# A change to a kernel

A Trainium2 kernel in Tile for eight cores. Each change is traced through the code before it is run; then its result is given, and at the end why.

## The inputs

From the reference program:

~~~python
kernel_name = 'mk_vit_tower_cls_d1_tok_img256_r4_590122'
~~~

The reference program's inputs, by name, type and shape, before any split over the cores:

~~~text
x: bfloat16 [16, 64, 56, 56]
cls_tok: bfloat16 [1, 1, 64]
L0_tok_W1: bfloat16 [576, 64]
L0_tok_b1: bfloat16 [64]
L0_tok_W2: bfloat16 [64, 576]
L0_tok_b2: bfloat16 [576]
L0_tok_W3: bfloat16 [576, 64]
L0_tok_b3: bfloat16 [64]
L0_attn_w_norm1: bfloat16 [64]
L0_attn_w_qkv: bfloat16 [64, 192]
L0_attn_w_out: bfloat16 [64, 64]
L0_attn_b_out: bfloat16 [64]
L0_attn_w_norm2: bfloat16 [64]
L0_ffn_router_w1: bfloat16 [64, 32]
L0_ffn_router_b1: bfloat16 [32]
L0_ffn_router_w2: bfloat16 [32, 6]
L0_ffn_router_b2: bfloat16 [6]
L0_ffn_expert_w1: bfloat16 [6, 64, 64]
L0_ffn_expert_b1: bfloat16 [6, 64]
L0_ffn_expert_w2: bfloat16 [6, 64, 64]
L0_ffn_expert_b2: bfloat16 [6, 64]
L0_ffn_expert_w3: bfloat16 [6, 64, 64]
L0_ffn_expert_b3: bfloat16 [6, 64]
~~~

## The kernel

This version passes the check below. Parts that the changes do not touch are left out, as marked.

~~~python
from concourse import bass, mybir
from concourse.libnrt import (
    PhysicalAddress,
    get_dma_mask_from_physical,
    logical_to_physical_core_id,
)
dt = mybir.dt
A = mybir.AluOpType
F = mybir.ActivationFunctionType
AX = mybir.AxisListType
BF, FP = dt.bfloat16, dt.float32
EPS_N = 1e-6
EPS_LN = 1e-5
N_IMG = 2
CORES = 8
ACT_PAIRS = (2,)
MAGIC = float(0x5F3759DF)
# ... lines 18 to 25 stand in the diff
    ins = {k: v[tuple(slice(None) for _ in v.shape)] for k, v in ins.items()}
    x = ins["x"]
    V, S, P, G, SP = nc.vector, nc.scalar, nc.tensor, nc.gpsimd, nc.sync
    def bc(ap, shape):
        return ap.broadcast_to(shape)
    from contextlib import ExitStack
    with ExitStack() as st:
        pool = lambda name, bufs, **k: st.enter_context(tc.tile_pool(name=name, bufs=bufs, **k))
        cst = pool("cst", 1)
# ... lines 35 to 42 stand in the diff
        def pss(name, dtype=FP):
            return sm.tile([128, 512 if dtype == FP else 1024], dtype, name=name, tag="sm")
        At, Ct = [], []
        for i in range(N_IMG):
            a = img_p.tile([128, 56, 58], BF, name=f"A{i}")
            c = img_p.tile([128, 28, 58], BF, name=f"C{i}")
            G.memset(a[:, :, 0:1], 0.0)
            G.memset(a[:, :, 57:58], 0.0)
            G.memset(a[0:64, 0:1, :], 0.0)
            G.memset(c[:, :, 0:1], 0.0)
            G.memset(c[:, :, 57:58], 0.0)
            G.memset(c[64:128, 27:28, :], 0.0)
            At.append(a)
            Ct.append(c)
        W1, W2, W3 = ins["L0_tok_W1"], ins["L0_tok_W2"], ins["L0_tok_W3"]
# ... lines 58 to 61 left out
        w3a = cst.tile([128, 3, 128], BF, name="w3a")
        w3c = cst.tile([128, 3, 2, 128], BF, name="w3c")
        V.memset(w1c[:], 0.0)
        V.memset(w3c[:], 0.0)
        SP.dma_start(out=w1a[0:64], in_=W1v[:, 0:3, :])
        SP.dma_start(out=w1a[64:128], in_=W1v[:, 3:6, :])
        SP.dma_start(out=w1c[0:64, :, 0, :], in_=W1v[:, 6:9, :])
        SP.dma_start(out=w1c[64:128, :, 1, :], in_=W1v[:, 6:9, :])
# ... lines 70 to 80 left out
        SP.dma_start(out=w2n[0:64], in_=W2)
        SP.dma_start(out=w2n[64:128], in_=W2)
        bb = cst.tile([128, 16], BF, name="bb")
        V.memset(bb[:], 0.0)
        b2v = ins["L0_tok_b2"].rearrange("(c k) -> c k", k=9)
        SP.dma_start(out=bb[0:64, 0:3], in_=b2v[:, 0:3])
        SP.dma_start(out=bb[64:128, 0:3], in_=b2v[:, 3:6])
        SP.dma_start(out=bb[0:64, 3:6], in_=b2v[:, 6:9])
        SP.dma_start(out=bb[64:128, 3:6], in_=b2v[:, 6:9])
        b1v = ins["L0_tok_b1"].unsqueeze(1)
        SP.dma_start(out=bb[0:64, 6:7], in_=b1v)
        SP.dma_start(out=bb[64:128, 6:7], in_=b1v)
        eb1 = ins["L0_ffn_expert_b1"].rearrange("(a two) f -> (two f) a", two=2)
        eb2 = ins["L0_ffn_expert_b2"].rearrange("(a two) f -> (two f) a", two=2)
# ... lines 95 to 102 stand in the diff
        load_img(0, 14, 28)
        load_img(0, 42, 56)
        bf = cst.tile([128, 16], FP, name="bf")
        V.tensor_copy(bf[:], bb[:])
        negb2 = cst.tile([128, 3], FP, name="negb2")
        V.tensor_scalar(negb2[:], bf[:, 10:13], -1.0, None, A.mult)
        w2a = cst.tile([128, 3, 2, 64], BF, name="w2a")
# ... lines 110 to 116 left out
        SP.dma_start(out=w3a[0:64, :, 0:64], in_=W3v[:, 0:3, :])
        SP.dma_start(out=w3a[64:128, :, 0:64], in_=W3v[:, 3:6, :])
        SP.dma_start(out=w3c[0:64, :, 0, 0:64], in_=W3v[:, 6:9, :])
        SP.dma_start(out=w3c[64:128, :, 1, 0:64], in_=W3v[:, 6:9, :])
        rows = cst.tile([1, 2, 64], BF, name="rows")
        SP.dma_start(out=rows[:, 0, :], in_=ins["L0_tok_b3"].unsqueeze(0))
        SP.dma_start(out=rows[:, 1, :], in_=ins["cls_tok"][0])
        def centre(dst, src, shape, name):
            m = cst.tile(shape[:-1], FP, name=name)
            V.tensor_reduce(m[:], src, AX.X, A.add)
            V.tensor_scalar(m[:], m[:], -1.0 / 64, None, A.mult)
            V.tensor_tensor(dst, src, bc(m[:].unsqueeze(len(shape) - 1), shape), A.add)
        centre(w3a[:, :, 64:128], w3a[:, :, 0:64], [128, 3, 64], "m3a")
        for h in range(2):
            centre(w3c[:, :, h, 64:128], w3c[:, :, h, 0:64], [128, 3, 64], f"m3c{h}")
        rc = cst.tile([1, 2, 64], BF, name="rc")
        centre(rc[:], rows[:], [1, 2, 64], "mrow")
        b3row = cst.tile([1, 4, 2, 64], BF, name="b3row")
        V.tensor_copy(b3row[:, :, 0, :], bc(rows[:, 0:1, :], [1, 4, 64]))
        V.tensor_copy(b3row[:, :, 1, :], bc(rc[:, 0:1, :], [1, 4, 64]))
        clsrow = cst.tile([1, 2, 64], BF, name="clsrow")
        V.tensor_copy(clsrow[:, 0, :], rows[:, 1, :])
        V.tensor_copy(clsrow[:, 1, :], rc[:, 1, :])
        ones = cst.tile([1, 512], BF, name="ones")
        V.memset(ones[:], 1.0)
        one_l = cst.tile([1, 128], BF, name="one_l")
        V.memset(one_l[:], 1.0)
        V.memset(one_l[:, 64:65], 0.0)
        hot = cst.tile([1, 128], BF, name="hot")
        V.memset(hot[:], 0.0)
        V.memset(hot[:, 64:65], 1.0)
        cvec = cst.tile([128, 3], FP, name="cvec")
# ... lines 149 to 151 left out
        ident = cst.tile([128, 128], BF, name="ident")
# ... lines 153 to 166 left out
        SP.dma_start(out=wqkv[0:64], in_=ins["L0_attn_w_qkv"])
        SP.dma_start(out=wqkv[64:128], in_=ins["L0_attn_w_qkv"])
        wqs = cst.tile([128, 192], BF, name="wqs")
        V.tensor_scalar(wqs[:], wqkv[:], bf[:, 14:15], None, A.mult)
        wq = cst.tile([128, 128], BF, name="wq")
        wkk = cst.tile([128, 128], BF, name="wkk")
        wo = cst.tile([128, 128], BF, name="wo")
        for t, c0 in ((wq, 0), (wkk, 64)):
            V.memset(t[:], 0.0)
            V.tensor_copy(t[0:64, 0:64], wqs[0:64, c0 : c0 + 64])
            V.tensor_copy(t[64:128, 64:128], wqs[64:128, c0 : c0 + 64])
        V.memset(wo[:], 0.0)
        SP.dma_start(out=wo[0:64, 0:64], in_=ins["L0_attn_w_out"])
        SP.dma_start(out=wo[64:128, 64:128], in_=ins["L0_attn_w_out"])
# ... lines 181 to 186 left out
        SP.dma_start(out=borow1[:], in_=ins["L0_attn_b_out"].unsqueeze(0))
        borow = cst.tile([1, 8, 64], BF, name="borow")
        V.tensor_copy(borow[:], bc(borow1[:].unsqueeze(1), [1, 8, 64]))
        w2rep = cst.tile([128, 64], BF, name="w2rep")
        SP.dma_start(out=w2rep[:], in_=ins["L0_attn_w_norm2"].partition_broadcast(128))
# ... lines 192 to 194 left out
        V.memset(ew2[:], 0.0)
        w1e = ins["L0_ffn_expert_w1"].rearrange("e d h -> d e h")
        w2e = ins["L0_ffn_expert_w2"].rearrange("(a two) h f -> two h a f", two=2)
        for h in range(2):
            r = slice(64 * h, 64 * h + 64)
            SP.dma_start(out=ew1n[r, 0:384].rearrange("p (e h) -> p e h", h=64), in_=w1e)
# ... lines 201 to 210 stand in the diff
        V.tensor_copy(br2[:], bc(br1[:].unsqueeze(1), [1, 6, 6]))
        eb3 = cst.tile([6, 64], BF, name="eb3")
        SP.dma_start(out=eb3[:], in_=ins["L0_ffn_expert_b3"])
        cm = cst.tile([128, 128], BF, name="cm")
        V.memset(cm[:], 0.0)
        V.memset(cm[0:64, 0:64], -1.0 / 64)
        V.memset(cm[64:128, 64:128], -1.0 / 64)
        V.tensor_tensor(cm[:], cm[:], ident[:], A.add)
        pc = pss("pc")
        P.matmul(pc[:, 0:416], cm[:], ew1n[:], start=True, stop=True)
        ew1 = cst.tile([128, 384], BF, name="ew1")
        V.tensor_copy(ew1[:], pc[:, 0:384])
        rw1 = cst.tile([128, 2, 32], BF, name="rw1")
        V.memset(rw1[:], 0.0)
        V.tensor_copy(rw1[0:64, 0, :], pc[0:64, 384:416])
        V.tensor_copy(rw1[64:128, 1, :], pc[64:128, 384:416])
        b2l = cst.tile([128, 3, 6], BF, name="b2l")
        V.memset(b2l[:], 0.0)
        for a in range(3):
            if a in ACT_PAIRS:
                continue
            V.tensor_copy(b2l[0:64, a, 2 * a : 2 * a + 1], bb[0:64, 10 + a : 11 + a])
            V.tensor_copy(b2l[64:128, a, 2 * a + 1 : 2 * a + 2], bb[64:128, 10 + a : 11 + a])
        pb = pss("pb")
# ... lines 235 to 237 left out
        V.tensor_tensor(b3p[:], pb[0:6, 0:64], eb3[:], A.add)
        bmat = {}
        for n in (6, 2):
            nh = n // 2
            rsel = cst.tile([6, 6 * n], BF, name=f"rsel{n}")
            G.memset(rsel[:], 1.0)
            G.affine_select(rsel[:], rsel[:], [[1, 6 * n]], A.is_ge, 0.0, base=0, channel_multiplier=-n)
            G.affine_select(rsel[:], rsel[:], [[-1, 6 * n]], A.is_ge, 0.0, base=n - 1, channel_multiplier=n)
            pr = pss("pr")
            P.matmul(pr[0 : 6 * n, 0:64], rsel[:], b3p[:], start=True, stop=True)
            mk = cst.tile([6 * n, n], FP, name=f"mk{n}")
            V.tensor_reduce(
                mk[:], ident[0 : 6 * n, 0 : 6 * n].rearrange("p (e k) -> p k e", e=6), AX.X, A.add
# ... lines 251 to 253 left out
            b = cst.tile([6 * n, nh, 2, 64], BF, name=f"bmat{n}")
            for h in range(2):
                V.tensor_tensor(
                    b[:, :, h, :],
                    bc(rep[:].unsqueeze(1), [6 * n, nh, 64]),
                    bc(mk[:, h * nh : (h + 1) * nh].unsqueeze(2), [6 * n, nh, 64]),
                    A.mult,
                )
# ... lines 262 to 270 stand in the diff
        lh = img_p.tile([128, 2, 64], BF, name="lh")
        kvm = [img_p.tile([128, 144], BF, name=f"kvm{i}") for i in range(N_IMG)]
        onec = cst.tile([128, 1], BF, name="onec")
        V.memset(onec[:], 1.0)
        def rsqrt(xv, shape, name):
            y = wk2.tile(shape, FP, name=name + "y")
            a = wk2.tile(shape, FP, name=name + "a")
            V.tensor_scalar(y[:].bitcast(dt.int32), xv.bitcast(dt.int32), -0.5, MAGIC, A.mult, A.add)
            for _ in range(2):
                G.tensor_tensor(a[:], y[:], y[:], A.mult)
                G.tensor_tensor(a[:], a[:], xv, A.mult)
# ... lines 282 to 306 stand in the diff
                                stop=False,
                            )
# ... lines 309 to 322 stand in the diff
                        for h in range(2):
                            P.matmul(
                                sp[h][:, cc, 0:392],
                                w2a[64 * h : 64 * h + 64, j, :, :].rearrange("p a b -> p (a b)"),
                                h1[64 * h : 64 * h + 64, cc, :],
                                start=True,
                                stop=True,
                            )
                    for h in range(2):
                        s = wk3.tile([128, 14, 56], BF, name="sg")
                        S.activation(
                            s[:].rearrange("p (a b) c -> p a (b c)", a=2),
                            sp[h][:, :, 0:392],
                            F.Sigmoid,
                            bias=bf[:, j : j + 1],
                        )
                        t0 = 1568 * h + 784 * d
                        V.tensor_tensor(
                            prodA[i][j][:, t0 : t0 + 784].rearrange("p (a b) -> p a b", b=56),
                            a[:, 28 * h + 14 * d : 28 * h + 14 * d + 14, j : j + 56],
                            s[:],
                            A.mult,
                        )
                for j in range(3):
                    sp = psb("spc")
                    for cc in range(2):
                        P.matmul(sp[:, cc, 0:392], w2c[:, j, :], h1[:, cc, :], start=True, stop=True)
                    s = wk3.tile([128, 14, 56], BF, name="sg")
                    S.activation(
                        s[:].rearrange("p (a b) c -> p a (b c)", a=2),
                        sp[:, :, 0:392],
                        F.Sigmoid,
                        bias=bf[:, 3 + j : 4 + j],
                    )
                    V.tensor_tensor(
                        prodC[i][j][:, 784 * d : 784 * d + 784].rearrange("p (a b) -> p a b", b=56),
                        c[:, 14 * d : 14 * d + 14, j : j + 56],
                        s[:],
# ... lines 361 to 414 stand in the diff
            kt = img_p.tile([128, 1664], BF, name=f"kk{i}", tag=f"pc{i}0")
            qt = img_p.tile([128, 1664], BF, name=f"qq{i}", tag=f"pc{i}1")
# ... lines 417 to 450 stand in the diff
                np_ = 65 if t == 24 else 128
                P.matmul(gp[0:64, 0:64], xn[i][0:np_, t, :], kk[i][0:np_, t, :], start=t == 0, stop=t == 24)
            for t in range(25):
                np_ = 65 if t == 24 else 128
                P.matmul(gp[64:65, 0:64], onec[0:np_, :], kk[i][0:np_, t, :], start=t == 0, stop=t == 24)
            gt = wk2.tile([65, 2, 64], BF, name="gt")
            V.tensor_copy(gt[:], bc(gp[0:65, 0:64].unsqueeze(1), [65, 2, 64]))
            kps = pss("kps")
            P.matmul(kps[:, 0:144], flat(gt), flat(wv), start=True, stop=True)
            V.tensor_tensor(
                kvm[i][:, 0:128].rearrange("p (a b) -> p a b", a=2),
                kps[:, 0:144].rearrange("p (a b) -> p a b", a=2)[:, :, 0:64],
                kvmask[:, :, 0:64],
                A.mult,
            )
            V.tensor_tensor(
                kvm[i][:, 128:144].rearrange("p (a b) -> p a b", a=2),
                kps[:, 0:144].rearrange("p (a b) -> p a b", a=2)[:, :, 64:72],
# ... lines 469 to 558 stand in the diff
            nw = 128 * nh
            m = ns * n
            tp = pss("tpf", BF)
            tpv = tp[:].rearrange("p (a b) -> p a b", b=128)
            for a in range(ns * nh):
# ... lines 564 to 580 stand in the diff
            c = lambda k: r1[:, :, k]
            cb = lambda k: bc(r1[:, :, k : k + 1], [128, m, 6])
            ex = T("ex", [128, m, 6])
            e2 = T("e2", [128, m, 6])
            mk1 = T("mk1", [128, m, 6])
            mk2 = T("mk2", [128, m, 6])
            V.tensor_reduce(c(0), lg, AX.X, A.max)
            V.tensor_tensor(ex[:], lg, cb(0), A.subtract)
            S.activation(ex[:], ex[:], F.Exp)
            V.tensor_reduce(c(1), ex[:], AX.X, A.add)
            V.reciprocal(c(1), c(1))
            V.tensor_scalar(mk1[:], ex[:], 1.0, None, A.is_ge)
            V.scalar_tensor_tensor(e2[:], mk1[:], -2.0, ex[:], A.mult, A.add)
            V.tensor_reduce(c(2), e2[:], AX.X, A.max)
            V.tensor_tensor(mk2[:], e2[:], cb(2), A.is_ge)
            V.scalar_tensor_tensor(c(3), c(2), -1.0, c(1), A.add, A.mult)
            S.activation(c(4), c(3), F.Exp)
            V.tensor_scalar(c(5), c(4), 1.0, None, A.add)
            V.reciprocal(c(5), c(5))
            V.tensor_tensor(c(6), c(4), c(5), A.mult)
            G.tensor_tensor(mk1[:], mk1[:], cb(5), A.mult)
            G.tensor_tensor(mk2[:], mk2[:], cb(6), A.mult)
            wt = wk2.tile([6 * n, 2, 128], BF, name=f"wt{n}")
            wp = pss("wp", BF)
            for s_ in range(ns):
                w = T(f"w{s_}", [128, 6, 2, nh], BF)
                G.tensor_tensor(
                    w[:].rearrange("p e h i -> p i h e"),
                    mk1[:, n * s_ : n * s_ + n].rearrange("p (i h) e -> p i h e", h=2),
                    mk2[:, n * s_ : n * s_ + n].rearrange("p (i h) e -> p i h e", h=2),
                    A.add,
# ... lines 612 to 618 left out
            for s_ in range(ns):
                wb = img_p.tile([128, 3136], BF, name=f"wb{n}", tag=f"pa{par}{s_}")
                wb = wb[:, 0 : 3 * n * 128].rearrange("p (a k) -> p a k", a=3)
# ... lines 622 to 626 left out
        def moe(n, s_, ft, wt, wb, hs):
            nh = n // 2
            nw = 128 * nh
            h2s = []
            for a in range(3):
                z1 = psb("z1")
                for h in range(2):
                    P.matmul(
                        z1[:, h, 0:nw],
                        ew1[64 * h : 64 * h + 64, 128 * a : 128 * a + 128],
                        ft[64 * h : 64 * h + 64, s_, 0:nw],
                        start=True,
                        stop=True,
                    )
                hm = wk2.tile([128, 2, 384], BF, name="hm")
                S.activation(hm[:, :, 0:nw], z1[:, :, 0:nw], F.Relu, bias=bf[:, 7 + a : 8 + a])
                z2 = psb("z2")
                for h in range(2):
                    P.matmul(z2[:, h, 0:nw], ew2[:, a, :], hm[:, h, 0:nw], start=True, stop=True)
                h2 = wk2.tile([128, 2, 384], BF, name=f"h2{a}")
                wv_ = wb[s_][:, a, :].rearrange("p (h k) -> p h k", h=2)
                if a in ACT_PAIRS:
                    hr = wk2.tile([128, 2, 384], BF, name="hr")
                    S.activation(hr[:, :, 0:nw], z2[:, :, 0:nw], F.Relu, bias=bf[:, 10 + a : 11 + a])
                    G.tensor_tensor(h2[:, :, 0:nw], hr[:, :, 0:nw], wv_, A.mult)
                else:
                    V.scalar_tensor_tensor(h2[:, :, 0:nw], z2[:, :, 0:nw], negb2[:, a : a + 1], wv_, A.max, A.mult)
                h2s.append(h2)
            op = pss("op")
            P.matmul(op[:, 0 : 64 * n], wt[:, s_, :], bmat[n][:].rearrange("p a b c -> p (a b c)"), start=True, stop=False)
            P.matmul(op[:, 0 : 64 * n], ident[:], hs.rearrange("p a b -> p (a b)"), start=False, stop=False)
            for t in range(n):
                for a in range(3):
                    P.matmul(
                        op[:, 64 * t : 64 * t + 64],
                        h2s[a][:, t % 2, 128 * (t // 2) : 128 * (t // 2) + 128],
                        ew3[:, a, :],
                        start=False,
                        stop=a == 2 and t == n - 1,
                    )
            og = wk2.tile([128, 384], BF, name="og")
            S.copy(og[:, 0 : 64 * n], op[:, 0 : 64 * n])
            return og
# ... lines 670 to 674 left out
        cc = st.enter_context(tc.collective(replica_groups=groups, shared_outs=[l[:] for l in land], sems=9))
        def store_own(og, c):
            if c < 8:
                tk, _ = tile_tokens(6 * (c % 4))
# ... lines 679 to 688 left out
        def store_peers(c):
            if c < 8:
                tk, _ = tile_tokens(6 * (c % 4))
                dst = out[:, 1 + tk : 1 + tk + 768, :].rearrange("(r i) t d -> i r (t d)", i=2)[c // 4]
                SP.dma_start(out=dst[1:8], in_=land[c][:].rearrange("r t d -> r (t d)"))
# ... lines 694 to 699 left out
        def gather(c, og):
            n = 6 if c < 8 else 2
            src = og[:, 0 : 64 * n]
            for arm in tc.SwitchCoreId([mybir.EngineType.Pool, mybir.EngineType.SP], n=128):
                me = arm.logical % CORES
                root = arm.logical - me
                rp = logical_to_physical_core_id(root, arm.node_id_4, trn_type="TRN2")
                if me == 0:
                    if c == 0:
                        cc.wait_entry_barrier(synchronizes=[l[:] for l in land])
                    total = 0
                    for r in range(1, CORES):
                        ph = logical_to_physical_core_id(root + r, arm.node_id_4, trn_type="TRN2")
                        total += bin(get_dma_mask_from_physical(ph, rp)).count("1")
                    cc.wait_inc(cc.sems[c], total, acquire=[land[c][:]])
                    store_own(og, c)
                    store_peers(c)
                else:
                    pa = PhysicalAddress.from_phys(rp, node_id=arm.node_id_4)
                    cc.remote_dma(
                        land[c][me - 1].rearrange("(t p) d -> p t d", p=128),
                        src.rearrange("p (t d) -> p t d", d=64),
                        remote_sem=cc.sems[c],
                        pid=pa.pnc,
# ... lines 724 to 753 stand in the diff
~~~

## The check

Each version is built for the chip and then run in the instruction-level simulator with its race detector on. The run must end, and the outputs must be finite and agree with the reference within bounds. A version can fail by a data race, a semaphore race, a deadlock, NaN or inf, wrong values, a read of memory that it has not written, or a refusal by the build. The simulator fills memory that was never written with NaN and refuses most reads of bytes that still belong to an earlier tile. Tile gives a tile its slot at its first write; tiles of one tag take their slots in the order in which the code first writes them, while other ready work may be reordered; a deadlock over slots is found when the kernel is built.

## Change 1, to the kernel above

~~~diff
--- before.py
+++ after.py
@@ -18,8 +18,9 @@
 def input_shard_spec():
     return {"x": (("core_a", "core_b", "hbm"), None, None, None)}
 def tile_tokens(t):
-    half = t // 12
-    return 1568 * half + 128 * (t - 12 * half), half
+    quarter, k = divmod(t, 6)
+    half, d = quarter % 2, quarter // 2
+    return 1568 * half + 768 * d + 128 * k, half
 def kernel(tc, ins, outs):
     nc = tc.nc
     out = outs[0]
@@ -35,8 +36,8 @@
         img_p = pool("img", 1)
         wk2 = pool("wk2", 2)
         wk3 = pool("wk3", 3)
-        big = pool("big", 3, space=bass.MemoryType.PSUM)
-        sm = pool("sm", 2, space=bass.MemoryType.PSUM)
+        big = pool("big", 2, space=bass.MemoryType.PSUM)
+        sm = pool("sm", 4, space=bass.MemoryType.PSUM)
         dram = pool("dram", 2, space=bass.MemoryType.DRAM)
         def psb(name):
             return big.tile([128, 2, 512], FP, name=name, tag="big")
@@ -95,8 +96,8 @@
         SP.dma_start(out=bb[:, 7:10], in_=eb1)
         SP.dma_start(out=bb[:, 10:13], in_=eb2)
         rb1 = ins["L0_ffn_router_b1"].unsqueeze(1)
-        SP.dma_start(out=bb[0:32, 13:14], in_=rb1)
-        SP.dma_start(out=bb[32:64, 13:14], in_=rb1)
+        for k in range(4):
+            SP.dma_start(out=bb[32 * k : 32 * k + 32, 13:14], in_=rb1)
         wn1 = ins["L0_attn_w_norm1"].unsqueeze(1)
         SP.dma_start(out=bb[0:64, 14:15], in_=wn1)
         SP.dma_start(out=bb[64:128, 14:15], in_=wn1)
@@ -201,10 +202,10 @@
             SP.dma_start(out=ew1n[r, 384:416], in_=ins["L0_ffn_router_w1"])
             SP.dma_start(out=ew2[r, :, r], in_=w2e[h])
         SP.dma_start(out=ew3[:], in_=ins["L0_ffn_expert_w3"].rearrange("(a two) f o -> (two f) a o", two=2))
-        rw2 = cst.tile([64, 2, 6], BF, name="rw2")
+        rw2 = cst.tile([128, 2, 6], BF, name="rw2")
         V.memset(rw2[:], 0.0)
-        SP.dma_start(out=rw2[0:32, 0, :], in_=ins["L0_ffn_router_w2"])
-        SP.dma_start(out=rw2[32:64, 1, :], in_=ins["L0_ffn_router_w2"])
+        for k in range(4):
+            SP.dma_start(out=rw2[32 * k : 32 * k + 32, k % 2, :], in_=ins["L0_ffn_router_w2"])
         br1 = cst.tile([1, 6], BF, name="br1")
         SP.dma_start(out=br1[:], in_=ins["L0_ffn_router_b2"].unsqueeze(0))
         br2 = cst.tile([1, 6, 6], BF, name="br2")
@@ -262,9 +263,9 @@
             bmat[n] = b
         prodA = [[img_p.tile([128, 3136], BF, name=f"pa{i}{j}") for j in range(3)] for i in range(N_IMG)]
         prodC = [[img_p.tile([128, 1664], BF, name=f"pc{i}{j}") for j in range(3)] for i in range(N_IMG)]
-        hsb = [img_p.tile([128, 25, 64], BF, name=f"h{i}") for i in range(N_IMG)]
-        xn = [img_p.tile([128, 25, 64], BF, name=f"xn{i}") for i in range(N_IMG)]
-        xl = [img_p.tile([128, 25, 64], BF, name=f"xl{i}") for i in range(N_IMG)]
+        hh = [img_p.tile([128, 25, 128], BF, name=f"h{i}") for i in range(N_IMG)]
+        xn = [img_p.tile([128, 25, 64], BF, name="xn0")]
+        xl = [img_p.tile([128, 25, 64], BF, name="xl0")]
         kk, qq = {}, {}
         xt = [img_p.tile([128, 13, 128], BF, name=f"xt{i}") for i in range(N_IMG)]
         lf = img_p.tile([128, 2, 64], BF, name="lf")
@@ -282,25 +283,20 @@
                 G.tensor_scalar(a[:], a[:], -0.5, 1.5, A.mult, A.add)
                 G.tensor_tensor(y[:], y[:], a[:], A.mult)
             return y
-        def rowsum(dst, src, n, folds, name):
-            w = 64
-            for k in range(folds):
-                w //= 2
-                nm = 7 if n <= 7 else 13
-                t = wk2.tile([128, nm, w], FP, name=f"fold{nm}_{w}")
-                G.tensor_tensor(t[:, 0:n, :], src[:, :, 0:w], src[:, :, w : 2 * w], A.add)
-                src = t[:, 0:n, :]
-            V.tensor_reduce(dst, src, AX.X, A.add)
-        def tok(i):
+        def fold(dst, src):
+            w = src.shape[-1] // 2
+            G.tensor_tensor(dst, src[:, :, 0:w], src[:, :, w : 2 * w], A.add)
+        def tok(i, d):
             a, c = At[i], Ct[i]
-            for d in range(2):
-                hp = psb("h1p")
+            if True:
+                h1 = wk2.tile([128, 2, 392], BF, name="h1")
                 for cc in range(2):
+                    hp = pss("h1p")
                     y = 14 * d + 7 * cc
                     for j in range(3):
                         for h in range(2):
                             P.matmul(
-                                hp[64 * h : 64 * h + 64, cc, 0:392],
+                                hp[64 * h : 64 * h + 64, 0:392],
                                 w1a[:, j, :],
                                 a[:, 28 * h + y : 28 * h + y + 7, j : j + 56],
                                 start=j == 0,
@@ -309,14 +305,13 @@
                     for j in range(3):
                         for h in range(2):
                             P.matmul(
-                                hp[64 * h : 64 * h + 64, cc, 0:392],
+                                hp[64 * h : 64 * h + 64, 0:392],
                                 w1c[:, j, h, :],
                                 c[:, y : y + 7, j : j + 56],
                                 start=False,
                                 stop=j == 2,
                             )
-                h1 = wk2.tile([128, 2, 392], BF, name="h1")
-                V.tensor_scalar(h1[:], hp[:, :, 0:392], bf[:, 6:7], 0.0, A.add, A.max)
+                    V.tensor_scalar(h1[:, cc, :], hp[:, 0:392], bf[:, 6:7], 0.0, A.add, A.max)
                 for j in range(3):
                     sp = [psb("sp0"), psb("sp1")]
                     for cc in range(2):
@@ -361,54 +356,63 @@
                         A.mult,
                     )
         def p2(i, g):
-            n = 7 if g == 3 else 6
-            tiles = list(range(6 * g, 6 * g + 6))
-            ts = slice(6 * g, 6 * g + n)
-            if g == 3:
-                ts = slice(18, 25)
-            hb = psb("hb")
-            hv = hb[:].rearrange("p b (t f) -> p (b t) f", f=128)
-            P.matmul(hb[:, 0, :], ones[:, 0:128], b3row[:].rearrange("p a b c -> p (a b c)"), start=True, stop=False)
-            P.matmul(hb[:, 1, 0:256], ones[:, 0:128], b3row[:, 0:2].rearrange("p a b c -> p (a b c)"), start=True, stop=False)
-            for s_, t in enumerate(tiles):
-                tk, half = tile_tokens(t)
-                for j in range(3):
-                    P.matmul(hv[:, s_, :], prodA[i][j][:, tk : tk + 128], w3a[:, j, :], start=False, stop=False)
-                pos = tk - 1568 * half
-                for j in range(3):
-                    P.matmul(hv[:, s_, :], prodC[i][j][:, pos : pos + 128], w3c[:, j, half, :], start=False, stop=j == 2 and s_ in (3, 5))
-            if n == 7:
-                P.matmul(hv[:, 6, :], one_l[:], b3row[:, 0].rearrange("p b c -> p (b c)"), start=True, stop=False)
+            n = 12 + g
+            t0 = 12 * g
+            ts = slice(t0, t0 + n)
+            for b0 in range(t0, t0 + 12, 4):
+                hb = pss("hb")
+                hv = hb[:].rearrange("p (t f) -> p t f", f=128)
+                P.matmul(hb[:], ones[:, 0:128], b3row[:].rearrange("p a b c -> p (a b c)"), start=True, stop=False)
+                for s_ in range(4):
+                    tk, half = tile_tokens(b0 + s_)
+                    for j in range(3):
+                        P.matmul(hv[:, s_, :], prodA[i][j][:, tk : tk + 128], w3a[:, j, :], start=False, stop=False)
+                    pos = tk - 1568 * half
+                    for j in range(3):
+                        P.matmul(
+                            hv[:, s_, :],
+                            prodC[i][j][:, pos : pos + 128],
+                            w3c[:, j, half, :],
+                            start=False,
+                            stop=j == 2 and s_ == 3,
+                        )
+                V.tensor_copy(hh[i][:, b0 : b0 + 4, :], hv)
+            if g:
+                hb = pss("hl")
+                hv = hb[:, 0:128]
+                P.matmul(hv, one_l[:], b3row[:, 0].rearrange("p b c -> p (b c)"), start=True, stop=False)
                 for h in range(2):
                     for j in range(3):
                         tk = 1568 * h + 1536
-                        P.matmul(hv[32 * h : 32 * h + 32, 6, :], prodA[i][j][:, tk : tk + 32], w3a[:, j, :], start=False, stop=False)
+                        P.matmul(hv[32 * h : 32 * h + 32, :], prodA[i][j][:, tk : tk + 32], w3a[:, j, :], start=False, stop=False)
                     for j in range(3):
-                        P.matmul(hv[32 * h : 32 * h + 32, 6, :], prodC[i][j][:, 1536:1568], w3c[:, j, h, :], start=False, stop=False)
-                P.matmul(hv[:, 6, :], hot[:], clsrow[:].rearrange("p b c -> p (b c)"), start=False, stop=True)
-            V.tensor_copy(hsb[i][:, ts, :], hv[:, 0:n, 0:64])
-            sq = wk2.tile([128, 7, 64], BF, name="sq")
-            sq = sq[:, 0:n, :]
-            S.activation(sq, hv[:, 0:n, 64:128], F.Square)
-            v = wk2.tile([128, n], FP, name=f"v{n}")
-            rowsum(v[:], sq, n, 2, "fa")
+                        P.matmul(hv[32 * h : 32 * h + 32, :], prodC[i][j][:, 1536:1568], w3c[:, j, h, :], start=False, stop=False)
+                P.matmul(hv, hot[:], clsrow[:].rearrange("p b c -> p (b c)"), start=False, stop=True)
+                V.tensor_copy(hh[i][:, 24, :], hv)
+            hc = hh[i][:, ts, 64:128]
+            sq = wk2.tile([128, 13, 64], BF, name="sq")
+            S.activation(sq[:, 0:n, :], hc, F.Square)
+            f1 = wk2.tile([128, 13, 32], FP, name="f1")
+            fold(f1[:, 0:n, :], sq[:, 0:n, :])
+            v = wk2.tile([128, 13], FP, name="v")
+            V.tensor_reduce(v[:, 0:n], f1[:, 0:n, :], AX.X, A.add)
             vv = wk2.tile([128, 2, n], FP, name=f"vv{n}")
-            V.tensor_scalar(vv[:, 0, :], v[:], (1 + EPS_N) / 64, EPS_N * EPS_LN, A.mult, A.add)
-            V.tensor_scalar(vv[:, 1, :], v[:], 1.0 / 64, EPS_LN, A.mult, A.add)
+            V.tensor_scalar(vv[:, 0, :], v[:, 0:n], (1 + EPS_N) / 64, EPS_N * EPS_LN, A.mult, A.add)
+            V.tensor_scalar(vv[:, 1, :], v[:, 0:n], 1.0 / 64, EPS_LN, A.mult, A.add)
             rr = rsqrt(vv[:], [128, 2, n], f"r{n}")
-            V.tensor_tensor(xn[i][:, ts, :], hv[:, 0:n, 64:128], bc(rr[:, 0, :].unsqueeze(2), [128, n, 64]), A.mult)
+            V.tensor_tensor(xn[i][:, ts, :], hc, bc(rr[:, 0, :].unsqueeze(2), [128, n, 64]), A.mult)
             ra = wk2.tile([128, n], FP, name=f"ra{n}")
             G.tensor_tensor(ra[:], vv[:, 0, :], rr[:, 0, :], A.mult)
             G.tensor_tensor(ra[:], ra[:], rr[:, 1, :], A.mult)
+            tp = pss("tp", BF)
+            tpv = tp[:].rearrange("p (a b) -> p a b", b=128)
+            for a in range(6):
+                P.transpose(tpv[:, a, :], xn[i][:, t0 + 2 * a : t0 + 2 * a + 2, :].rearrange("p a b -> p (a b)"), ident[:])
+            if g:
+                P.transpose(tpv[0:64, 6, :], xn[i][:, 24, :], ident[:])
+                V.tensor_copy(xt[i][0:64, 12, :], tpv[0:64, 6, :])
+            V.tensor_copy(xt[i][:, 6 * g : 6 * g + 6, :], tpv[:, 0:6, :])
             G.tensor_tensor(xl[i][:, ts, :], xn[i][:, ts, :], bc(ra[:].unsqueeze(2), [128, n, 64]), A.mult)
-            tp = pss("tp", BF)
-            tpv = tp[:, 0:512].rearrange("p (a b) -> p a b", b=128)
-            for a in range(3):
-                P.transpose(tpv[:, a, :], xn[i][:, 6 * g + 2 * a : 6 * g + 2 * a + 2, :].rearrange("p a b -> p (a b)"), ident[:])
-            V.tensor_copy(xt[i][:, 3 * g : 3 * g + 3, :], tpv[:, 0:3, :])
-            if n == 7:
-                P.transpose(tpv[0:64, 3, :], xn[i][:, 24, :], ident[:])
-                V.tensor_copy(xt[i][0:64, 12, :], tpv[0:64, 3, :])
         def flat(t):
             return t[:].rearrange("p a b -> p (a b)")
         def p2b(i):
@@ -417,34 +421,29 @@
             kk[i] = kt[:, 0:1600].rearrange("p (t f) -> p t f", f=64)
             qq[i] = qt[:].rearrange("p (a b) -> p a b", b=128)
             def elu1(dst, ps, w):
-                e = wk2.tile([128, 1024], BF, name="e")
+                e = wk3.tile([128, 512], BF, name="e")
                 S.activation(e[:, 0:w], ps[:, 0:w], F.Exp, bias=cvec[:, 2:3])
                 V.scalar_tensor_tensor(dst, e[:, 0:w], 1.0, ps[:, 0:w], A.min, A.max)
-            for p0, np_ in ((0, 7), (7, 6)):
-                kb = psb("kb")
-                kf = flat(kb)
-                w = 64 * (2 * np_ - (p0 + np_ == 13))
-                P.matmul(kf[:, 0:512], ones[:, 0:128], ones[:, 0:512], start=True, stop=False)
-                P.matmul(kf[:, 512:w], ones[:, 0:128], ones[:, 0 : w - 512], start=True, stop=False)
-                for a in range(np_):
-                    last = a == 3 or a == np_ - 1
-                    if p0 + a < 12:
-                        P.matmul(kf[:, 128 * a : 128 * a + 128], xt[i][:, p0 + a, :], wkk[:], start=False, stop=last)
-                    else:
-                        P.matmul(kf[:, 128 * a : 128 * a + 64], xt[i][0:64, 12, :], wkk[0:64, 0:64], start=False, stop=last)
-                elu1(kk[i][:, 2 * p0 : 2 * p0 + w // 64, :].rearrange("p a b -> p (a b)"), kf, w)
-            for p0, np_ in ((0, 8), (8, 5)):
-                qb = psb("qb")
-                qf = flat(qb)
-                for c0 in range(0, np_, 4):
-                    c1 = min(c0 + 4, np_)
-                    cols = slice(128 * c0, 128 * c1)
-                    P.matmul(qf[:, cols], ones[:, 0:128], ones[:, 0 : 128 * (c1 - c0)], start=True, stop=False)
-                    if p0 + c1 <= 12:
-                        P.matmul(qf[:, cols], wq[:], xt[i][:, p0 + c0 : p0 + c1, :].rearrange("p a b -> p (a b)"), start=False, stop=True)
-                    else:
-                        P.matmul(qf[:, cols], wq[0:64, :], xt[i][0:64, 12, :], start=False, stop=True)
-                elu1(qq[i][:, p0 : p0 + np_, :].rearrange("p a b -> p (a b)"), qf, 128 * np_)
+            kf_ = kt[:]
+            for p0 in (0, 4, 8):
+                kb = pss("kb")
+                P.matmul(kb[:], ones[:, 0:128], ones[:, 0:512], start=True, stop=False)
+                for a in range(4):
+                    P.matmul(kb[:, 128 * a : 128 * a + 128], xt[i][:, p0 + a, :], wkk[:], start=False, stop=a == 3)
+                elu1(kf_[:, 128 * p0 : 128 * p0 + 512], kb, 512)
+            for p0 in (0, 4, 8):
+                qb = pss("qb")
+                P.matmul(qb[:], ones[:, 0:128], ones[:, 0:512], start=True, stop=False)
+                P.matmul(qb[:], wq[:], xt[i][:, p0 : p0 + 4, :].rearrange("p a b -> p (a b)"), start=False, stop=True)
+                elu1(qt[:, 128 * p0 : 128 * p0 + 512], qb, 512)
+            lb = pss("lb")
+            P.matmul(lb[:, 0:192], ones[:, 0:128], ones[:, 0:192], start=True, stop=False)
+            P.matmul(lb[:, 0:64], xt[i][0:64, 12, :], wkk[0:64, 0:64], start=False, stop=False)
+            P.matmul(lb[:, 64:192], wq[0:64, :], xt[i][0:64, 12, :], start=False, stop=True)
+            e = wk2.tile([128, 192], BF, name="el")
+            S.activation(e[:], lb[:, 0:192], F.Exp, bias=cvec[:, 2:3])
+            V.scalar_tensor_tensor(kf_[:, 1536:1600], e[:, 0:64], 1.0, lb[:, 0:64], A.min, A.max)
+            V.scalar_tensor_tensor(qt[:, 1536:1664], e[:, 64:192], 1.0, lb[:, 64:192], A.min, A.max)
         def kv(i):
             gp = pss("gp")
             for t in range(25):
@@ -469,90 +468,102 @@
                 kvmask[:, :, 64:72],
                 A.mult,
             )
-        def p3a(i, g):
-            n = 12 + g
-            npair = 6
-            ts = slice(12 * g, 12 * g + n)
-            p0 = 6 * g
-            nd = psb("nd")
-            nf = flat(nd)
-            dn = pss("dn")
-            for a in range(npair):
-                P.matmul(nf[:, 128 * a : 128 * a + 128], qq[i][:, p0 + a, :], kvm[i][:, 0:128], start=True, stop=True)
-                P.matmul(dn[:, 16 * a : 16 * a + 16], qq[i][:, p0 + a, :], kvm[i][:, 128:144], start=True, stop=True)
-            if n == 13:
-                P.matmul(nf[:, 768:832], qq[i][0:64, 12, :], kvm[i][0:64, 0:64], start=True, stop=True)
-                P.matmul(dn[:, 96:104], qq[i][0:64, 12, :], kvm[i][0:64, 128:136], start=True, stop=True)
-            z = wk2.tile([128, 8 * n], FP, name=f"z{n}")
-            V.tensor_scalar(z[:], dn[:, 0 : 8 * n], EPS_N, None, A.add)
-            V.reciprocal(z[:], z[:])
-            o = wk2.tile([128, 13, 64], BF, name="o")
-            V.tensor_tensor(
-                flat(o)[:, 0 : 64 * n].rearrange("p (t d) -> p t d", d=8),
-                nf[:, 0 : 64 * n].rearrange("p (t d) -> p t d", d=8),
-                bc(z[:].unsqueeze(2), [128, 8 * n, 8]),
-                A.mult,
-            )
-            tp = pss("tpo", BF)
-            tpv = tp[:].rearrange("p (a b) -> p a b", b=128)
-            ot = wk2.tile([128, 7, 128], BF, name="ot")
-            for a in range(npair):
-                P.transpose(tpv[:, a, :], o[:, 2 * a : 2 * a + 2, :].rearrange("p a b -> p (a b)"), ident[:])
-            if n == 13:
-                P.transpose(tpv[0:64, 6, :], o[:, 12, :], ident[:])
-                S.copy(ot[0:64, 6, :], tpv[0:64, 6, :])
-            S.copy(ot[:, 0:6, :], tpv[:, 0:6, :])
-            w = 64 * n
-            xlf = xl[i][:, ts, :].rearrange("p a b -> p (a b)")
-            hsf = hsb[i][:, ts, :].rearrange("p a b -> p (a b)")
+        def p3a(i, subs):
+            t0 = subs[0][0]
+            n = sum(m for _, m in subs)
             bof = borow[:].rearrange("p a b -> p (a b)")
-            def h1_passes(hf, more):
-                for c0, c1 in ((0, 512), (512, w)):
-                    P.matmul(hf[:, c0:c1], ones[:, 0:128], bof[:, 0 : c1 - c0], start=True, stop=False)
-                    for a in range(c0 // 128, min(c1 // 128, 6)):
-                        P.matmul(hf[:, 128 * a : 128 * a + 128], ot[:, a, :], wo[:], start=False, stop=False)
-                    if n == 13 and c0 == 512:
-                        P.matmul(hf[:, 768:832], ot[0:64, 6, :], wo[0:64, 0:64], start=False, stop=False)
-                    adds = [xlf] + more
-                    for k, m in enumerate(adds):
-                        P.matmul(hf[:, c0:c1], ident[:], m[:, c0:c1], start=False, stop=k == len(adds) - 1)
-            def view(hf):
-                return hf[:, 0:w].rearrange("p (t f) -> p t f", f=64)
-            hf = flat(psb("h1b"))
-            h1_passes(hf, [])
-            hv = view(hf)
-            sq = wk2.tile([128, 13, 64], BF, name="sqb")
-            sq = sq[:, 0:n, :]
-            S.activation(sq, hv, F.Square)
+            h1s = wk2.tile([128, 13, 64], BF, name="h1s")
+            f1 = wk2.tile([128, 13, 32], FP, name="f1")
+            z = wk2.tile([128, 13, 8], FP, name="z")
+            ots = []
+            for u, m in subs:
+                p0, d0 = u // 2, u - t0
+                nd = pss("nd")
+                for a in range(3):
+                    P.matmul(nd[:, 144 * a : 144 * a + 144], qq[i][:, p0 + a, :], kvm[i][:], start=True, stop=True)
+                if m == 7:
+                    P.matmul(nd[:, 432:496], qq[i][0:64, 12, :], kvm[i][0:64, 0:64], start=True, stop=True)
+                    P.matmul(nd[:, 496:504], qq[i][0:64, 12, :], kvm[i][0:64, 128:136], start=True, stop=True)
+                nv = nd[:, 0:432].rearrange("p (a b) -> p a b", b=144)
+                V.tensor_scalar(
+                    z[:, d0 : d0 + 6, :].rearrange("p (a b) c -> p a (b c)", b=2), nv[:, :, 128:144], EPS_N, None, A.add
+                )
+                if m == 7:
+                    V.tensor_scalar(z[:, d0 + 6, :], nd[:, 496:504], EPS_N, None, A.add)
+                V.reciprocal(z[:, d0 : d0 + m, :], z[:, d0 : d0 + m, :])
+                o = wk3.tile([128, 7, 64], BF, name="o")
+                V.tensor_tensor(
+                    o[:, 0:6, :].rearrange("p (a b) (c d) -> p a (b c) d", b=2, d=8),
+                    nv[:, :, 0:128].rearrange("p a (c d) -> p a c d", d=8),
+                    bc(z[:, d0 : d0 + 6, :].rearrange("p (a b) c -> p a (b c)", b=2).unsqueeze(3), [128, 3, 16, 8]),
+                    A.mult,
+                )
+                if m == 7:
+                    V.tensor_tensor(
+                        o[:, 6, :].rearrange("p (c d) -> p c d", d=8),
+                        nd[:, 432:496].rearrange("p (c d) -> p c d", d=8),
+                        bc(z[:, d0 + 6, :].unsqueeze(2), [128, 8, 8]),
+                        A.mult,
+                    )
+                tp = pss("tpo", BF)
+                tpv = tp[:].rearrange("p (a b) -> p a b", b=128)
+                ot = wk3.tile([128, 4, 128], BF, name="ot")
+                for a in range(3):
+                    P.transpose(tpv[:, a, :], o[:, 2 * a : 2 * a + 2, :].rearrange("p a b -> p (a b)"), ident[:])
+                if m == 7:
+                    P.transpose(tpv[0:64, 3, :], o[:, 6, :], ident[:])
+                    S.copy(ot[0:64, 3, :], tpv[0:64, 3, :])
+                S.copy(ot[:, 0:3, :], tpv[:, 0:3, :])
+                w = 64 * m
+                hb = pss("h1b")
+                P.matmul(hb[:, 0:w], ones[:, 0:128], bof[:, 0:w], start=True, stop=False)
+                for a in range(3):
+                    P.matmul(hb[:, 128 * a : 128 * a + 128], ot[:, a, :], wo[:], start=False, stop=False)
+                if m == 7:
+                    P.matmul(hb[:, 384:448], ot[0:64, 3, :], wo[0:64, 0:64], start=False, stop=False)
+                P.matmul(hb[:, 0:w], ident[:], xl[i][:, u : u + m, :].rearrange("p a b -> p (a b)"), start=False, stop=True)
+                hs = h1s[:, d0 : d0 + m, :]
+                S.copy(hs, hb[:, 0:w].rearrange("p (t f) -> p t f", f=64))
+                sq = wk2.tile([128, 7, 64], FP, name="sqb")
+                G.tensor_tensor(sq[:, 0:m, :], hs, hs, A.mult)
+                fold(f1[:, d0 : d0 + m, :], sq[:, 0:m, :])
             ms = wk2.tile([128, n], FP, name=f"ms{n}")
-            rowsum(ms[:], sq, n, 1, "fb")
+            V.tensor_reduce(ms[:], f1[:, 0:n, :], AX.X, A.add)
             V.tensor_scalar(ms[:], ms[:], 1.0 / 64, EPS_N, A.mult, A.add)
             rs = rsqrt(ms[:], [128, n], f"s{n}")
-            tt = wk2.tile([128, 13, 64], BF, name="tt")
-            V.tensor_tensor(tt[:, 0:n, :], hv, bc(rs[:].unsqueeze(2), [128, n, 64]), A.mult)
-            t2 = wk2.tile([128, 13, 64], BF, name="t2")
-            G.tensor_tensor(t2[:, 0:n, :], tt[:, 0:n, :], bc(w2rep[:].unsqueeze(1), [128, n, 64]), A.mult)
-            hf = flat(psb("h2b"))
-            h1_passes(hf, [hsf, flat(t2)])
-            hv = view(hf)
-            hp = wk2.tile([128, 13, 64], BF, name="hp")
-            S.copy(hp[:, 0:n, :], hv)
-            sq3 = wk2.tile([128, 13, 64], FP, name="sqc")
-            sq3 = sq3[:, 0:n, :]
-            S.activation(sq3, hv, F.Square)
+            hp = wk3.tile([128, 13, 64], BF, name="hp")
+            f2 = wk2.tile([128, 2, 13, 32], FP, name="f2")
+            for u, m in subs:
+                d0 = u - t0
+                w = 64 * m
+                tt = wk2.tile([128, 7, 64], BF, name="tt")
+                V.tensor_tensor(tt[:, 0:m, :], h1s[:, d0 : d0 + m, :], bc(rs[:, d0 : d0 + m].unsqueeze(2), [128, m, 64]), A.mult)
+                t2 = wk2.tile([128, 7, 64], BF, name="t2")
+                G.tensor_tensor(t2[:, 0:m, :], tt[:, 0:m, :], bc(w2rep[:].unsqueeze(1), [128, m, 64]), A.mult)
+                hb = pss("h2b")
+                adds = [h1s[:, d0 : d0 + m, :], hh[i][:, u : u + m, 0:64], t2[:, 0:m, :]]
+                for k, mv in enumerate(adds):
+                    P.matmul(
+                        hb[:, 0:w].rearrange("p (t f) -> p t f", f=64), ident[:], mv, start=k == 0, stop=k == len(adds) - 1
+                    )
+                hv = hp[:, d0 : d0 + m, :]
+                S.copy(hv, hb[:, 0:w].rearrange("p (t f) -> p t f", f=64))
+                sq = wk2.tile([128, 7, 64], FP, name="sqc")
+                S.activation(sq[:, 0:m, :], hv, F.Square)
+                fold(f2[:, 0, d0 : d0 + m, :], hv)
+                fold(f2[:, 1, d0 : d0 + m, :], sq[:, 0:m, :])
             s1 = wk2.tile([128, 4, n], FP, name=f"st{n}")
-            V.tensor_reduce(s1[:, 0, :], hv, AX.X, A.add)
-            rowsum(s1[:, 1, :], sq3, n, 1, "fb")
+            V.tensor_reduce(s1[:, 0:2, :], f2[:, :, 0:n, :], AX.X, A.add)
             V.scalar_tensor_tensor(s1[:, 2, :], s1[:, 0, :], -1.0 / 64, s1[:, 0, :], A.mult, A.mult)
             V.tensor_tensor(s1[:, 1, :], s1[:, 1, :], s1[:, 2, :], A.add)
             V.tensor_scalar(s1[:, 1, :], s1[:, 1, :], 0.0, 1.0 / 64, A.max, A.mult)
             V.tensor_scalar(s1[:, 3, :], s1[:, 1, :], EPS_LN, None, A.add)
             r2 = rsqrt(s1[:, 3, :], [128, n], f"s{n}")
-            f = wk2.tile([128, 13, 64], BF, name="f")
-            V.tensor_tensor(f[:, 0:n, :], hv, bc(r2[:].unsqueeze(2), [128, n, 64]), A.mult)
-            if n == 13:
-                G.tensor_copy(lf[:, i, :], f[:, 12, :])
-                G.tensor_copy(lh[:, i, :], hp[:, 12, :])
+            f = wk3.tile([128, 13, 64], BF, name="f")
+            V.tensor_tensor(f[:, 0:n, :], hp[:, 0:n, :], bc(r2[:].unsqueeze(2), [128, n, 64]), A.mult)
+            if subs[-1][1] == 7:
+                G.tensor_copy(lf[:, i, :], f[:, n - 1, :])
+                G.tensor_copy(lh[:, i, :], hp[:, n - 1, :])
             return f, hp
         def route(ns, n, f, par):
             nh = n // 2
@@ -564,17 +575,18 @@
                 P.transpose(tpv[:, a, :], f[:, 2 * a : 2 * a + 2, :].rearrange("p a b -> p (a b)"), ident[:])
             ft = wk2.tile([128, 2, 384], BF, name="ft")
             S.copy(ft[:, 0:ns, 0:nw], tp[:, 0 : ns * nw].rearrange("p (s k) -> p s k", s=ns))
-            rp = psb("rp")
+            rp = pss("rp")
             for s_ in range(ns):
-                P.matmul(rp[0:64, s_, 0:nw], flat(rw1), ft[:, s_, 0:nw], start=True, stop=True)
-            rh = wk2.tile([64, 2, 384], BF, name="rh")
-            S.activation(rh[:, 0:ns, 0:nw], rp[0:64, 0:ns, 0:nw], F.Relu, bias=bf[0:64, 13:14])
+                P.matmul(rp[64 * s_ : 64 * s_ + 64, 0:nw], flat(rw1), ft[:, s_, 0:nw], start=True, stop=True)
+            rh = wk2.tile([128, 384], BF, name="rh")
+            S.activation(rh[0 : 64 * ns, 0:nw], rp[0 : 64 * ns, 0:nw], F.Relu, bias=bf[0 : 64 * ns, 13:14])
             lp = pss("lp")
             for s_ in range(ns):
                 P.matmul(lp[:, 6 * n * s_ : 6 * n * s_ + 6 * n], ones[:, 0:128], br2[:, 0:n, :].rearrange("p a b -> p (a b)"), start=True, stop=False)
                 for a in range(nh):
                     c0 = 6 * n * s_ + 12 * a
-                    P.matmul(lp[:, c0 : c0 + 12], rh[:, s_, 128 * a : 128 * a + 128], flat(rw2), start=False, stop=a == nh - 1)
+                    r_ = slice(64 * s_, 64 * s_ + 64)
+                    P.matmul(lp[:, c0 : c0 + 12], rh[r_, 128 * a : 128 * a + 128], flat(rw2)[r_], start=False, stop=a == nh - 1)
             lg = lp[:, 0 : 6 * m].rearrange("p (t e) -> p t e", e=6)
             T = lambda name, shape, d=FP: wk2.tile(shape, d, name=f"{name}_{m}")
             r1 = T("r1", [128, m, 8])
@@ -724,30 +736,41 @@
                         routing_id=pa.rid,
                         dma_engine_mask=get_dma_mask_from_physical(arm.pa.phys, rp),
                     )
-        tok(0)
+        tok(0, 0)
         load_img(1, 0, 28)
         load_img(1, 28, 56)
         load_c(1)
-        tok(1)
-        for i in range(N_IMG):
-            for g in range(4):
-                p2(i, g)
-        for i in range(N_IMG):
+        tok(0, 1)
+        xn1 = img_p.tile([128, 28, 58], BF, name="xn1", tag="C0")
+        xl1 = img_p.tile([128, 56, 58], BF, name="xl1", tag="A0")
+        for t, dst in ((xn1, xn), (xl1, xl)):
+            dst.append(t[:].rearrange("p a b -> p (a b)")[:, 0:1600].rearrange("p (t f) -> p t f", f=64))
+        p2(0, 0)
+        tok(1, 0)
+        p2(0, 1)
+        tok(1, 1)
+        p2(1, 0)
+        p2(1, 1)
+        def finish(p):
+            i, subs, f, hp, k = p
+            ns = len(subs)
+            ft, wt, wb = route(ns, 6, f, k % 2)
+            for s_ in range(ns):
+                og = moe(6, s_, ft, wt, wb, hp[:, 6 * s_ : 6 * s_ + 6, :])
+                gather(4 * i + subs[s_][0] // 6, og)
+        pend = []
+        k = 0
+        for i, parts in ((0, [[(0, 6), (6, 6)], [(12, 6), (18, 7)]]), (1, [[(18, 7)], [(0, 6), (6, 6)], [(12, 6)]])):
             p2b(i)
             kv(i)
-        pend = None
-        def finish(p):
-            k, f, hp = p
-            ft, wt, wb = route(2, 6, f, k % 2)
-            for s_ in range(2):
-                og = moe(6, s_, ft, wt, wb, hp[:, 6 * s_ : 6 * s_ + 6, :])
-                gather(2 * k + s_, og)
-        for k in range(4):
-            f, hp = p3a(k // 2, k % 2)
-            if pend:
-                finish(pend)
-            pend = (k, f, hp)
-        finish(pend)
-        ft, wt, wb = route(1, 2, lf, 0)
-        og = moe(2, 0, ft, wt, wb, lh[:])
-        gather(8, og)
+            for subs in parts:
+                f, hp = p3a(i, subs)
+                pend.append((i, subs, f, hp, k))
+                k += 1
+                if len(pend) > 1:
+                    finish(pend.pop(0))
+                if i == 1 and len(subs) == 2:
+                    ft, wt, wb = route(1, 2, lf, 0)
+                    og = moe(2, 0, ft, wt, wb, lh[:])
+                    gather(8, og)
+        finish(pend.pop(0))
~~~

### Trace

1. Hunks in the diff's order.
 - `tile_tokens`: a new tile-to-token map.
 - PSUM pools: `big` 3→2, `sm` 2→4.
 - `bb` column 13 and `rw2`: filled on 128 partitions instead of 64.
 - `hsb` becomes `hh` (128 wide); `xn`/`xl` keep one tile each, the second images living in tags `C0` and `A0`.
 - `rowsum` becomes `fold`.
 - `tok(i, d)`: `h1p` moves to `sm`, one tile per `cc`.
 - `p2`: 12 or 13 tiles in groups of 4; `p2b`: `sm` groups of 512 columns plus `lb`.
 - `p3a(i, subs)`: rewritten per sub-group.
 - `route`: `rp` is one `sm` bank, with `s_` on partitions; `rh` is `[128, 384]`; the `lp` matmuls read rows `r_`.
 - Driver: new order, image 1 in three parts.

2. Token map. t=0 gives quarter 0, token 0; t=6 gives quarter 1, half 1, token 1568; t=17 gives quarter 2, k=5, d=1, token 768+640=1408; t=23 gives 1568+768+640=2976. Does p2(i,0) need products of d=1? Its tiles end at 767 within a half, and `tok` with d=0 writes 784. In any case p2(0,0) follows tok(0,1) and p2(1,0) follows tok(1,1). The store base `tile_tokens(6 * (c % 4))` gives 0, 1568, 768, 2336, each with 768 consecutive tokens. These four ranges and the 32-token tails cover each image.

3. PSUM capacity. `big` is 2 slots × 2 banks and `sm` is 4 × 1 bank, 8 banks in all. Can two `big` slots deadlock? `sp0` and `sp1` are first written in that order, both are read by Sigmoid, then the next j takes them. `z1` is released by the `hm` activation. `sm` tiles are each evacuated before many more are needed. No cycle shows.

4. Tag reuse. `xn1` on `C0` is 28·58=1624 ≥ 1600 elements, and `xl1` on `A0` is 3248. Their first writes are in p2(1,0), after the last reads of C0 and A0 in tok(0,1). `kt`/`qt` on `pc{i}0` and `pc{i}1` follow p2(i,1). `wb` on `pa{par}{s_}` goes k=0:0, 1:1, 2:0, tail:0, 3:1, 4:0, and every earlier holder's `moe` has been issued by then. Slots close.

5. `tok`: `hp[64 * h : 64 * h + 64, 0:392]` starts at j=0 for h=0 and h=1. The Trainium skill (PSUM) limits the clearing by a first matmul to the written quadrants, so h=1 does not clear h=0. All these matmuls contract over 128 rows.

6. `p2`: four tiles × 128 columns fill one bank; one start, then accumulation, then a copy into `hh`. The `hl` tile is started over 128 partitions and 128 columns, and the M=32 matmuls add to it. `tp` holds 7·128=896 of 1024 bf16 columns. `fold` on GpSimd reads `sq` in SBUF, never PSUM. Closed.

7. `p2b`: three groups of 512 columns plus `lb` (64+128=192) write kk 0:1600 and qt 0:1664 wholly. The row ranges in each bank are rows 0 up, rows 0:64 or all 128, so every pair overlaps in rows.

8. `p3a`: `nd` uses 3·144=432, plus 64 and 8, up to 504 columns. No accumulation is pending, so repeated starts lose nothing. The 4-D views merge legally: b stride 64 equals 8·8. `z` is written for 6 or 7 tiles before its reciprocal. For [(18,7)], n=7, and `f[:, n - 1, :]` is index 6, the leftover tile. `f2` is written over 0:n in both planes before the reduce. `hp` and `f` have three buffers with at most two outstanding. Rounding `h1s` to bf16 alters low bits only.

9. Driver order. Gathers run 0, 1, 2, 3, 7, 4, 8, 5 or similar? By hand: finish(k0) gives 0, 1; finish(k1) gives 2, 3; finish(k2) gives 7, then 8; finish(k3) gives 4, 5; finish(k4) gives 6. So the order is 0, 1, 2, 3, 7, 8, 4, 5, 6. Each has its own semaphore `cc.sems[c]`, c=0 is first with the entry barrier, and every core runs the same order. `lf` has both images (k=1, k=2) before c=8.

10. `route`, first product. `rp[64 * s_ : 64 * s_ + 64, 0:nw]` contracts over 128 rows with 64 columns at column position 0 or 64. The outputs lie in different quadrants of one bank and the row set is the same. The bias column 13 now holds values in all four 32-row blocks, and `rw2` rows 64:96 feed column block 0 and rows 96:128 block 1. With ns=1 only `rh[0:64]` is written and read. Values are right.

11. `route`, second product: `P.matmul(lp[:, c0 : c0 + 12], rh[r_, 128 * a : 128 * a + 128], flat(rw2)[r_], ...)`. For ns=2, n=6: s_=0 issues ones (row 0, columns 0:36), then a=0,1,2 with operands on rows 0:64 to columns 0, 12, 24. Then s_=1 issues ones (row 0, columns 36:72), then a=0,1,2 on rows 64:128 to columns 36, 48, 60. All are in the one bank of `lp`, on all four quadrants. Is the order between a row-0 matmul and a row-64 matmul enough? The first s_=1 product sits on row groups 2 and 3, while the ones matmul just ahead of it sits on row group 0. The groups are disjoint, so the array may run both at once.

12. The Trainium skill (PSUM) says different row tiles cannot access one bank at the same time, that software must keep them apart, and that such writes raise a collision or give silently wrong sums. Queue order on TensorE supplies no wait here. Tile emits only that queue order between two TensorE instructions, which is the stated exception across row tiles. The unchanged code puts split-row products in separate banks: `z1[:, h, 0:nw]` is one bank per h, and `sp[h]` is one tile per h. The old `rh[:, s_, ...]` kept both `s_` on rows 0:64.

13. Does anything else separate the pair? Nothing waits between the s_=1 ones matmul and its first product: `rh` is ready for both halves from one activation, and the earlier s_=0 products already waited for it. The accumulation also lands in the same columns 36:48 that ones has just written. So the conflict stands on every two-tile route, first in finish for k=0.

14. Weighing. Steps 2 to 10 close. The riskiest new access is `lp` written from rows 64:128 directly behind writes from row 0 of the array. A bank conflict between unordered TensorE writes is the forecast; the remaining doubt is whether the detector models row tiles.

Verdict before the run: it fails with a data race (chance of passing: 33 in 100).

### Result

The version failed with a data race.

~~~text
concourse.bass_interp.WorkerRaceCondition: Worker process crashed during simulation: 1 (exit code 1), 2 (exit code 1), 3 (exit code 1), 4 (exit code 1), 5 (exit code 1), 6 (exit code 1), 7 (exit code 1), 8 (exit code 1)
Worker 1 raised bass_rust.PsumBankConflict: PSUM bank conflict (core 0): PE WRITE(lp_1567) and the earlier PE WRITE(lp_1567) both use PSUM bank 5, partitions 0-31, and nothing orders them: the earlier instruction is PE instruction #1354 and engine PE is only synchronized with PE instructions through #1340. PSUM collision: two Tensor Engine matmuls from different row tiles (stationary operands at SBUF partitions 0 and 64, tiling mode 64x128) write the same PSUM bank quadrant (partitions 0-127 and 0-127) without ordering. The PE array runs different row tiles of one tiling mode concurrently; on  [cut]
Prior Instruction I-1571 :  PE Matmult out=[dt.float32@lp_1567_set+24:[[512, 128], [1, 12]]] in=[dt.bfloat16@rw2_275_set:[[12, 64], [1, 12]], dt.bfloat16@rh_1565_set+256:[[384, 64], [1, 128]]] start_tensor_calc=False stop_tensor_calc=True tile_size=(64, 128) tile_position=(0, 0) ldweights=False  layer=timed_kernel
Current Instruction I-1573 :  PE Matmult out=[dt.float32@lp_1567_set+36:[[512, 128], [1, 12]]] in=[dt.bfloat16@rw2_275_set+768:[[12, 64], [1, 12]], dt.bfloat16@rh_1565_set+24576:[[384, 64], [1, 128]]] start_tensor_calc=False stop_tensor_calc=False tile_size=(64, 128) tile_position=(64, 0) ldweights=False  layer=timed_kernel
Prior Instruction Traceback:
File "kernel.py", line 771, in kernel
finish(pend.pop(0))
File "kernel.py", line 757, in finish
ft, wt, wb = route(ns, 6, f, k % 2)
File "kernel.py", line 589, in route
P.matmul(lp[:, c0 : c0 + 12], rh[r_, 128 * a : 128 * a + 128], flat(rw2)[r_], start=False, stop=a == nh - 1)
~~~

## Trying a fix

Steps 11 and 12 found this fault in `lp`. The message reports two 64-row products: I-1571 at row 0, offset +24 (s_=0, a=2), and I-1573 at row 64, offset +36 (s_=1, a=0). A repair must keep both on one row set; zero-padded `rw2` does that.

~~~diff
--- before.py
+++ after.py
@@ -203,8 +203,8 @@
             SP.dma_start(out=ew2[r, :, r], in_=w2e[h])
         SP.dma_start(out=ew3[:], in_=ins["L0_ffn_expert_w3"].rearrange("(a two) f o -> (two f) a o", two=2))
-        rw2 = cst.tile([128, 2, 6], BF, name="rw2")
+        rw2 = cst.tile([128, 4, 6], BF, name="rw2")
         V.memset(rw2[:], 0.0)
         for k in range(4):
-            SP.dma_start(out=rw2[32 * k : 32 * k + 32, k % 2, :], in_=ins["L0_ffn_router_w2"])
+            SP.dma_start(out=rw2[32 * k : 32 * k + 32, k, :], in_=ins["L0_ffn_router_w2"])
         br1 = cst.tile([1, 6], BF, name="br1")
         SP.dma_start(out=br1[:], in_=ins["L0_ffn_router_b2"].unsqueeze(0))
@@ -586,6 +586,12 @@
                 for a in range(nh):
                     c0 = 6 * n * s_ + 12 * a
-                    r_ = slice(64 * s_, 64 * s_ + 64)
-                    P.matmul(lp[:, c0 : c0 + 12], rh[r_, 128 * a : 128 * a + 128], flat(rw2)[r_], start=False, stop=a == nh - 1)
+                    r_ = slice(0, 64 * ns)
+                    P.matmul(
+                        lp[:, c0 : c0 + 12],
+                        rh[r_, 128 * a : 128 * a + 128],
+                        flat(rw2)[r_, 12 * s_ : 12 * s_ + 12],
+                        start=False,
+                        stop=a == nh - 1,
+                    )
             lg = lp[:, 0 : 6 * m].rearrange("p (t e) -> p t e", e=6)
             T = lambda name, shape, d=FP: wk2.tile(shape, d, name=f"{name}_{m}")
~~~

With ns=2 every product contracts over rows 0:128, and with ns=1 over rows 0:64, so all start at row 0 and no second row tile writes `lp`. The zero blocks of `rw2` drop the other half's activations, which the Relu has written and which are finite. `rw2` grows by 24 bytes per partition. The main risk is a later fault in the new driver or the gathers that this crash hid, since simulation stopped in the first `finish`. Chance of passing: 80 in 100.

The patched version passed the check.

The run confirms that the patched version passes with both products on one row set, though not on a chip. The patch cures the fault and adds no wait. It gives up the split contraction: with ns=2, half the rows of each product multiply zeros. "A repair must keep both on one row set" is too strong, since a bank for each `s_`, as `z1` has, would do too. No other printed place needs mending.

## Why change 1 failed

The Trainium skill (PSUM) gives the rule: different row tiles may not access one bank at the same time, disjoint columns or not, and software must keep them apart. Before the change, a 64-row `rh` protected these lines. The skill measured error 1004 at four or more columns per matmul, and each product writes twelve; whether a chip would be harmed by this pair, with the s_=1 ones matmul between the two products, is not shown. This kernel on a chip: not run.

The trace in hindsight. The forecast was right. Steps 11 and 12 decided it: operands on rows 0:64 and 64:128 write the one `lp` bank, ordered by the queue alone.

Step 11 goes wrong on the pair in "The groups are disjoint, so the array may run both at once", said of the s_=1 ones matmul and the first s_=1 product. The reported earlier write is the last s_=0 product, which has the same 64x128 tile size. The ones matmul has one row, and the message speaks of row tiles of one tiling mode.

Step 13 repeats the pair in "Nothing waits between the s_=1 ones matmul and its first product", true in itself but not the reported conflict, whose columns do not overlap.

The result settles step 14's doubt: the detector does model row tiles. The patched version still issues the ones matmuls into the same bank and passes, but there every product starts at row 0, so that pass does not test the pair of step 11.

To carry over. When a change moves matmul operands to another start partition, list all matmuls of the same tile size that write one PSUM bank and quadrant, and check that no two of them use different row tiles unordered, whatever their columns.
